# A change to a kernel

A Trainium2 kernel in Tile for eight cores. Each change is traced through the code before it is run; then its result is given, and at the end why.

## The inputs

From the reference program:

~~~python
kernel_name = 'mk_flamingo_gated_d1_seqx_r4_5b9086'
~~~

The reference program's inputs, by name, type and shape, before any split over the cores:

~~~text
x: bfloat16 [4, 512, 256]
ctx_1024: bfloat16 [4, 512, 256]
g_xattn: bfloat16 [1]
g_ffn: bfloat16 [1]
L0_xattn_Wq: bfloat16 [256, 256]
L0_xattn_bq: bfloat16 [256]
L0_xattn_Wk: bfloat16 [256, 256]
L0_xattn_bk: bfloat16 [256]
L0_xattn_Wv: bfloat16 [256, 256]
L0_xattn_bv: bfloat16 [256]
L0_xattn_Wo: bfloat16 [256, 256]
L0_xattn_bo: bfloat16 [256]
L0_ffn_q_node_w: bfloat16 [15, 256]
L0_ffn_q_node_b: bfloat16 [15]
L0_ffn_q_w1: bfloat16 [16, 256, 64]
L0_ffn_q_b1: bfloat16 [16, 64]
L0_ffn_q_w2: bfloat16 [16, 64, 256]
L0_ffn_q_b2: bfloat16 [16, 256]
L0_ffn_k_node_w: bfloat16 [15, 256]
L0_ffn_k_node_b: bfloat16 [15]
L0_ffn_k_w1: bfloat16 [16, 256, 64]
L0_ffn_k_b1: bfloat16 [16, 64]
L0_ffn_k_w2: bfloat16 [16, 64, 256]
L0_ffn_k_b2: bfloat16 [16, 256]
L0_ffn_v_node_w: bfloat16 [15, 256]
L0_ffn_v_node_b: bfloat16 [15]
L0_ffn_v_w1: bfloat16 [16, 256, 64]
L0_ffn_v_b1: bfloat16 [16, 64]
L0_ffn_v_w2: bfloat16 [16, 64, 256]
L0_ffn_v_b2: bfloat16 [16, 256]
~~~

## The kernel

This version passes the check below.

~~~python
from contextlib import ExitStack
import ml_dtypes
import numpy as np
import concourse.bass as bass
from concourse import mybir
from concourse.kernels.custom_comms.operand import DstId, get_peer_info, remote_transfer
from concourse.libnrt import PhysicalAddress, logical_to_physical_core_id
F32 = mybir.dt.float32
F16 = mybir.dt.float16
BF = mybir.dt.bfloat16
ACT = mybir.ActivationFunctionType
ALU = mybir.AluOpType
AX = mybir.AxisListType
BIG = 2.0**100
SHIFT = -16 * float(np.log(2.0))
NODE_POS = {"k": 0, "v": 32, "q": 64}
def input_shard_spec():
    b = ("core_a", "core_b")
    return {"x": (b, None, None), "ctx_1024": (b, None, None)}
def _tree_matrix():
    rows = np.zeros((16, 16), np.float32)
    for leaf in range(16):
        node = leaf + 15
        rights = 0
        while node > 0:
            parent = (node - 1) // 2
            right = node == 2 * parent + 2
            rows[parent, leaf] = 1.0 if right else -1.0
            rights += int(right)
            node = parent
        rows[15, leaf] = -rights
    return rows
def kernel(tc, ins, outs):
    nc = tc.nc
    out = outs[0]
    PE, V, S, G, SP = nc.tensor, nc.vector, nc.scalar, nc.gpsimd, nc.sync
    tree = _tree_matrix()
    bf = ml_dtypes.bfloat16
    def u16(m):
        return np.ascontiguousarray(m).view(np.uint16).reshape(128, -1)
    rm = np.zeros((128, 2), np.float32)
    for h in range(8):
        rm[16 * h : 16 * h + 16, h % 2] = 1.0
    c1 = np.concatenate([u16(np.eye(128).astype(bf)), u16(np.eye(128, dtype=np.float16)), u16(rm)], axis=1)
    c_1 = nc.inline_tensor(c1.view(bf), name="c_1")
    pl = np.zeros((128, 96), np.float16)
    nb = np.zeros((128, 2), bf)
    pm = np.zeros((96, 1024), bf)
    for n in NODE_POS.values():
        pl[n : n + 16, n : n + 16] = tree
        pl[n + 15, n + 16] = 1.0
        nb[n + 15] = 1.0
        pm[n : n + 16] = np.repeat(np.eye(16), 64, axis=1) * -BIG
    future = [np.arange(128)[:, None] > 2 * np.arange(64)[None, :] + p for p in range(2)]
    fm = (np.concatenate(future, axis=1) * -BIG).astype(bf)
    c2 = np.concatenate([u16(fm), u16(pl), u16(nb), u16(np.eye(128, dtype=np.float32))], axis=1)
    c_2 = nc.inline_tensor(c2.view(bf), name="c_2")
    c_pm = nc.inline_tensor(pm, name="c_pm")
    mk = np.zeros((2, 128, 256), np.float32)
    for p in range(2):
        mk[p] = np.where(np.arange(256)[None, :] <= 2 * np.arange(128)[:, None] + p, 0.0, -1e30)
    c_mask = nc.inline_tensor(mk, name="c_mask")
    with (
        tc.sbuf_pool(name="w", bufs=1) as W,
        tc.sbuf_pool(name="wk", bufs=2) as WK,
        tc.psum_pool(name="ps", bufs=3) as PS,
        tc.psum_pool(name="po", bufs=1) as PO,
    ):
        idle = W.tile([128, 512], BF, name="idle")
        warm = W.tile([128, 2], F32, name="warm")
        V.memset(warm[:], 0.0)
        V.memset(idle[:], 0.0)
        obank = PO.tile([128, 512], F32, name="obank")
        o_acc = obank[:, 0:272].rearrange("p (h d) -> p h d", h=16)
        V.memset(obank[:, 272:512], 0.0)
        par = V.snap(V.partition_id() % 2)
        kvpeer = W.tile([128, 2, 2, 256], F16, name="kvpeer")
        every = W.tile([128, 2, 8, 256], BF, name="every")
        def sb(shape, dt, name, src=None):
            t = W.tile(shape, dt, name=name)
            if src is not None:
                SP.dma_start(out=t[:], in_=src)
            return t
        wraw = {}
        def loadw(n, eng=SP):
            wraw[n] = W.tile([128, 2, 256], BF, name=n + "_raw")
            eng.dma_start(out=wraw[n][:], in_=ins["L0_xattn_" + n].rearrange("(t p) d -> p t d", p=128))
        S.activation(warm[:, 0:1], warm[:, 1:2], ACT.Exp)
        x2 = W.tile([128, 2, 512], BF, name="x2")
        S.dma_start(out=x2[:], in_=ins["x"][0].rearrange("(t q two) d -> q t (two d)", t=2, two=2))
        cs1 = sb([128, 260], BF, "cs1", c_1[:, :])
        idbf = cs1[:, 0:128]
        id16 = cs1[:, 128:256].bitcast(F16)
        rowm = cs1[:, 256:260].bitcast(F32)
        loadw("Wk")
        ctx_sb = W.tile([128, 4, 256], BF, name="ctx_sb")
        cv = ins["ctx_1024"][0].rearrange("(t p) d -> p t d", p=128)
        SP.dma_start(out=ctx_sb[:, 0:2], in_=cv[:, 0:2])
        loadw("Wq", S)
        bcb = W.tile([128, 4], BF, name="bcb")
        G.dma_start(out=bcb[:, 0:2], in_=ins["L0_xattn_bq"].rearrange("(t p) -> p t", p=128))
        G.dma_start(out=bcb[:, 2:4], in_=ins["L0_xattn_bk"].rearrange("(t p) -> p t", p=128))
        cs2 = sb([128, 482], BF, "cs2", c_2[:, :])
        pleaf = cs2[0:96, 128:224].bitcast(F16)
        nbc = cs2[0:96, 224:225]
        id32 = cs2[:, 226:482].bitcast(F32)
        loadw("Wv")
        SP.dma_start(out=ctx_sb[:, 2:4], in_=cv[:, 2:4])
        x_sb = W.tile([128, 2, 256], BF, name="x_sb")
        future = W.tile([128, 64], BF, name="future")
        nw_raw = W.tile([96, 256], BF, name="nw_raw")
        V.memset(nw_raw[:], 0.0)
        b2_s = W.tile([96, 3, 256], BF, name="b2_s")
        V.memset(b2_s[:], 0.0)
        V.memset(every[:, 0], 0.0)
        V.memset(every[:, 1, 0:4], 0.0)
        for r in range(4, 8, 2):
            S.copy(every[:, 1, r : r + 2], idle.rearrange("p (r d) -> p r d", r=2))
        w1, w2, w1raw = {}, {}, {}
        def load1(n):
            w1raw[n] = sb([128, 16, 128], BF, "w1r" + n, ins[f"L0_ffn_{n}_w1"].rearrange("l (p e) h -> p l (e h)", e=2))
            w1[n] = W.tile([128, 2, 16, 64], BF, name="w1" + n)
        def load2(n):
            w2[n] = sb([128, 8, 256], BF, "w2" + n, ins[f"L0_ffn_{n}_w2"].rearrange("(m l) h o -> (l h) m o", l=2))
        def loadb(i, n):
            o = NODE_POS[n]
            SP.dma_start(out=pm_s[o + 16 : o + 17, :], in_=ins[f"L0_ffn_{n}_b1"].rearrange("l h -> (l h)").unsqueeze(0))
            SP.dma_start(out=b2_s[o : o + 16, i, :], in_=ins[f"L0_ffn_{n}_b2"][:, :])
        bvb = sb([128, 256], BF, "bvb", ins["L0_xattn_bv"][:].unsqueeze(0).to_broadcast([128, 256]))
        gg = W.tile([128, 2], BF, name="gg")
        SP.dma_start(out=gg[:, 0:1], in_=ins["g_xattn"][:].unsqueeze(0).to_broadcast([128, 1]))
        loadw("Wo")
        bob = sb([128, 256], BF, "bob", ins["L0_xattn_bo"][:].unsqueeze(0).to_broadcast([128, 256]))
        load1("k")
        for n, o in NODE_POS.items():
            SP.dma_start(out=nw_raw[o : o + 15, :], in_=ins[f"L0_ffn_{n}_node_w"][:, :])
        load2("k")
        for n, o in NODE_POS.items():
            SP.dma_start(out=nbc[o : o + 15, :], in_=ins[f"L0_ffn_{n}_node_b"][:].unsqueeze(1))
        load1("v")
        pm_s = sb([96, 1024], BF, "pm_s", c_pm[:, :])
        loadb(0, "k")
        load2("v")
        loadb(1, "v")
        load1("q")
        load2("q")
        loadb(2, "q")
        SP.dma_start(out=gg[:, 1:2], in_=ins["g_ffn"][:].unsqueeze(0).to_broadcast([128, 1]))
        phalf = W.tile([128, 1], F32, name="phalf")
        G.memset(phalf[:], -0.5)
        shift = W.tile([128, 1], F32, name="shift")
        G.memset(shift[:], SHIFT)
        PT = [W.tile([128, 2 * t + 2, 16, 128], BF, name=f"PT{t}") for t in range(2)]
        for t in range(2):
            G.memset(PT[t][:, 2 * t + 1, :, 0:64], 0.0)
        V16 = W.tile([128, 4, 16, 17], F16, name="V16")
        nsel = W.tile([96, 2, 3, 128], F16, name="nsel")
        def ps(dt=F32, n=512):
            return PS.tile([128, n], dt, tag="m", name="m")
        def fill(n, w=128):
            for _ in range(n):
                PE.matmul(obank[:, 272 : 272 + w], lhsT=idle[:, 0:128], rhs=idle[:, 0:w], start=False, stop=True, skip_group_check=True)
        wT = {}
        def transw(n, copy):
            p = ps(BF, 1024)
            for dc in range(2):
                for oc in range(2):
                    PE.transpose(p[:, dc * 256 + oc * 128 : dc * 256 + (oc + 1) * 128], wraw[n][:, oc, dc * 128 : (dc + 1) * 128], idbf[:])
            wT[n] = W.tile([128, 2, 256], BF, name=n + "_T")
            copy(wT[n][:], p[:, 0:512].rearrange("p (a b) -> p a b", a=2))
        def layernorm(src, dst, t):
            st = WK.tile([128, 6], F32, name="st")
            ag = WK.tile([128, 2], F32, name="ag")
            rs = WK.tile([128, 1], F32, name="rs")
            V.bn_stats(st[:], src[:, t, :])
            V.bn_aggr(ag[:], st[:])
            V.tensor_scalar(rs[:], ag[:, 1:2], 1e-5, None, op0=ALU.add)
            G.tensor_tensor(rs[:], rs[:], phalf[:], op=ALU.pow)
            V.tensor_scalar(dst[:, t, :], src[:, t, :], ag[:, 0:1], rs[:, 0:1], op0=ALU.subtract, op1=ALU.mult)
        xn = W.tile([128, 2, 256], F16, name="xn")
        xst = W.tile([128, 2, 6], F32, name="xst")
        xag = W.tile([128, 2, 2], F32, name="xag")
        xrs = W.tile([128, 2], F32, name="xrs")
        bcol = W.tile([128, 4], F32, name="bcol")
        bqm = W.tile([128, 2, 2], F32, name="bqm")
        xnT = W.tile([128, 2, 256], F16, name="xnT")
        Q32 = W.tile([128, 2, 2, 256], F16, name="Q32")
        ctxT = W.tile([128, 2, 512], BF, name="ctxT")
        KT = W.tile([128, 2, 512], F16, name="KT")
        tg = W.tile([128, 2], F32, name="tg")
        xb = W.tile([128, 2, 256], F32, name="xb")
        tgbo = W.tile([128, 256], F32, name="tgbo")
        nbn = W.tile([96, 1], F32, name="nbn")
        def arrange(n, half):
            ls = slice(8 * half, 8 * half + 8)
            G.tensor_copy(w1[n][:, :, ls], w1raw[n][:, ls].rearrange("p l (e h) -> p e l h", e=2))
        def x_stats(t):
            V.bn_stats(xst[:, t], x2[:, t, bass.ds(par * 256, 256)])
            V.bn_aggr(xag[:, t], xst[:, t])
        def x_scale(t):
            V.tensor_scalar(xrs[:, t : t + 1], xag[:, t, 1:2], 1e-5, None, op0=ALU.add)
            G.tensor_tensor(xrs[:, t : t + 1], xrs[:, t : t + 1], phalf[:], op=ALU.pow)
        def x_norm(t):
            x_stats(t)
            x_scale(t)
        def x_apply(t):
            xt = x2[:, t, bass.ds(par * 256, 256)]
            V.tensor_scalar(xn[:, t, :], xt, xag[:, t, 0:1], xrs[:, t : t + 1], op0=ALU.subtract, op1=ALU.mult)
        def ctx_transpose(half):
            hs = slice(half * 256, half * 256 + 256)
            p = ps(BF, 1024)
            for dc in range(2):
                for t in range(2):
                    PE.transpose(p[:, dc * 256 + t * 128 : dc * 256 + (t + 1) * 128], ctx_sb[:, 2 * half + t, dc * 128 : (dc + 1) * 128], idbf[:])
            V.tensor_copy(ctxT[:, :, hs], p[:, 0:512].rearrange("p (a b) -> p a b", a=2))
        def keys(half, gs=(0, 1)):
            hs = slice(half * 256, half * 256 + 256)
            for g in gs:
                p = ps()
                for dc in range(2):
                    PE.matmul(p[:, 0:256], lhsT=wT["Wk"][:, dc, g * 128 : (g + 1) * 128], rhs=ctxT[:, dc, hs], start=dc == 0, stop=dc == 1)
                if half or g:
                    V.tensor_scalar(KT[:, g, hs], p[:, 0:256], bcol[:, 2 + g : 3 + g], None, op0=ALU.add)
                else:
                    S.activation(KT[:, g, hs], p[:, 0:256], ACT.Identity, bias=bcol[:, 2 + g : 3 + g])
        def qtrans(t):
            ts = slice(t * 128, (t + 1) * 128)
            p = ps(F16, 1024)
            for dc in range(2):
                PE.transpose(p[:, dc * 128 : (dc + 1) * 128], xn[:, t, dc * 128 : (dc + 1) * 128], id16[:])
            V.tensor_copy(xnT[:, :, ts], p[:, 0:256].rearrange("p (a b) -> p a b", a=2))
        def queries(t, g, on_act=False):
            ts = slice(t * 128, (t + 1) * 128)
            p = ps()
            for dc in range(2):
                PE.matmul(p[:, 0:128], lhsT=wT["Wq"][:, dc, g * 128 : (g + 1) * 128], rhs=xnT[:, dc, ts], start=dc == 0, stop=dc == 1)
            for hh in range(2):
                if on_act:
                    S.activation(Q32[:, g, hh, ts], p[:, 0:128], ACT.Identity, bias=bqm[:, hh, g : g + 1], scale=rowm[:, hh : hh + 1])
                else:
                    V.tensor_scalar(Q32[:, g, hh, ts], p[:, 0:128], bcol[:, g : g + 1], rowm[:, hh : hh + 1], op0=ALU.add, op1=ALU.mult)
        def vals(kbs):
            for kb in kbs:
                p = ps()
                for dc in range(2):
                    PE.matmul(p[:, 0:256], lhsT=ctxT[:, dc, kb * 128 : (kb + 1) * 128], rhs=wT["Wv"][:, dc, :], start=dc == 0, stop=dc == 1)
                V.tensor_tensor(V16[:, kb, :, 0:16], p[:, 0:256].rearrange("p (h d) -> p h d", h=16), bvb[:].rearrange("p (h d) -> p h d", h=16), op=ALU.add)
        idx = {"k": 0, "v": 1, "q": 2}
        O16 = W.tile([128, 2, 256], F16, name="O16")
        x1 = W.tile([128, 2, 256], F32, name="x1")
        z = W.tile([128, 2, 256], F32, name="z")
        zh = W.tile([128, 2, 2, 128], F16, name="zh")
        zl = W.tile([128, 2, 2, 128], F16, name="zl")
        sel = W.tile([96, 2, 128], F16, name="sel")
        nwT = W.tile([128, 2, 96], BF, name="nwT")
        def node_weights():
            p = ps(BF, 1024)
            nwv = nw_raw.rearrange("n (p e) -> n e p", e=2)
            for e in range(2):
                PE.transpose(p[:, e * 96 : (e + 1) * 96], nwv[:, e, :], idbf[0:96, 0:96])
            V.tensor_copy(nwT[:], p[:, 0:192].rearrange("p (a b) -> p a b", a=2))
        def heads(j):
            r, g, hh = j // 4, j // 2 % 2, j % 2
            return 8 * g + 2 * r + hh
        def score(t, kb, a, ST):
            q0 = 128 * t if kb < 2 * t + 1 else 128 * t + 64
            w = 128 * (t + 1) - q0
            diag = kb >= 2 * t
            s = ST.tile([128, 1024], F32, tag="st", name="st")
            for g in range(2):
                for i in range(2):
                    r = 2 * a + i
                    rs = slice(32 * r, 32 * r + 32)
                    c0 = i * 512 + g * 2 * w
                    PE.matmul(s[:, c0 : c0 + 2 * w], lhsT=KT[rs, g, kb * 128 : (kb + 1) * 128], rhs=Q32[rs, g, :, q0 : q0 + w], start=g == 0 or not diag, stop=not diag, skip_group_check=diag)
            halves = s.rearrange("p (i x) -> p i x", i=2)[:, :, 0 : 4 * w].rearrange("p i (h q) -> p i h q", h=4)
            for i in range(2 if diag else 0):
                PE.matmul(halves[:, i, :, 0:64], lhsT=idbf[:], rhs=future[:].unsqueeze(1).to_broadcast([128, 4, 64]), start=False, stop=True, skip_group_check=True)
            dst = PT[t][:, kb, 8 * a : 8 * a + 8, 128 - w : 128]
            S.activation(dst.rearrange("p (i h) q -> p i h q", i=2), halves, ACT.Exp, bias=shift[:, 0:1], scale=0.25)
        rcs = W.tile([128, 2, 16], F32, name="rcs")
        def normalize(t, o):
            V.reciprocal(rcs[:, t], o[:, :, 16])
            V.tensor_tensor(O16[:, t, :].rearrange("p (h d) -> p h d", h=16), o[:, :, 0:16], rcs[:, t].unsqueeze(2).to_broadcast([128, 16, 16]), op=ALU.mult)
        flag = W.tile([1, 1], mybir.dt.int32, name="flag")
        def guard():
            ge = WK.tile([128, 32], F32, name="ge")
            rv = rcs.rearrange("p t h -> p (t h)")
            V.tensor_scalar(ge[:], rv, 2.0**-110, None, op0=ALU.is_ge)
            V.scalar_tensor_tensor(ge[:], rv, 2.0**100, ge[:], op0=ALU.is_le, op1=ALU.mult)
            ok = WK.tile([128, 2], F32, name="ok")
            G.memset(ok[:, 1:2], 1.0)
            V.tensor_reduce(ok[:, 0:1], ge[:], axis=AX.X, op=ALU.min)
            yield
            p = ps()
            PE.matmul(p[0:1, 0:1], lhsT=ok[:, 0:1], rhs=ok[:, 1:2], start=True, stop=True)
            V.tensor_copy(flag[:], p[0:1, 0:1])
            yield
        def attend_with_max():
            masks = W.tile([128, 2, 256], F32, name="masks")
            S.dma_start(out=masks[:], in_=c_mask.rearrange("two q k -> q two k"))
            mask = W.tile([128, 256], F32, name="mask")
            V.tensor_copy(mask[:], masks[:, bass.ds(par, 1)].rearrange("q o k -> q (o k)"))
            quad = W.tile([128, 4], F32, name="quad")
            V.memset(quad[:], 0.0)
            for r in range(4):
                V.memset(quad[32 * r : 32 * r + 32, r : r + 1], 1.0)
            with tc.For_i(0, 16) as h:
                g, r, hh = h // 8, h % 8 // 2, h % 2
                qh = WK.tile([128, 256], F16, name="qh")
                qv = Q32.rearrange("p g h q -> p (g h) q")
                V.tensor_copy(qh[:], qv[:, bass.ds(g * 2 + hh, 1)].rearrange("p o q -> p (o q)"))
                m = WK.tile([128, 1], F32, name="mh")
                V.tensor_copy(m[:], quad[:, bass.ds(r, 1)])
                V.tensor_scalar(qh[:], qh[:], m[:, 0:1], None, op0=ALU.mult)
                kh = WK.tile([128, 512], F16, name="kh")
                V.tensor_copy(kh[:], KT[:, bass.ds(g, 1)].rearrange("p o k -> p (o k)"))
                vh = WK.tile([128, 4, 17], F16, name="vh")
                V.tensor_copy(vh[:], V16[:, :, bass.ds(h, 1)].rearrange("p k o d -> p k (o d)"))
                for t in range(2):
                    nk = 256 * (t + 1)
                    p = ps()
                    PE.matmul(p[:, 0:nk], lhsT=qh[:, t * 128 : (t + 1) * 128], rhs=kh[:, 0:nk], start=True, stop=True)
                    s = WK.tile([128, 512], F32, name="s")
                    if t:
                        V.tensor_copy(s[:, 0:256], p[:, 0:256])
                    V.tensor_tensor(s[:, nk - 256 : nk], p[:, nk - 256 : nk], mask[:], op=ALU.add)
                    mx = WK.tile([128, 1], F32, name="mx")
                    V.tensor_reduce(mx[:], s[:, 0:nk], axis=AX.X, op=ALU.max, negate=True)
                    nmx = WK.tile([128, 1], F32, name="nmx")
                    V.tensor_scalar(nmx[:], mx[:], 0.25, None, op0=ALU.mult)
                    P = WK.tile([128, 512], F16, name="P")
                    S.activation(P[:, 0:nk], s[:, 0:nk], ACT.Exp, bias=nmx[:, 0:1], scale=0.25)
                    pt = ps(F16, 1024)
                    for kb in range(nk // 128):
                        PE.transpose(pt[:, kb * 128 : (kb + 1) * 128], P[:, kb * 128 : (kb + 1) * 128], id16[:])
                    Pt = WK.tile([128, 512], F16, name="Pt")
                    S.copy(Pt[:, 0:nk], pt[:, 0:nk])
                    o = o_acc
                    for kb in range(nk // 128):
                        PE.matmul(o[:, 0, :], lhsT=Pt[:, kb * 128 : (kb + 1) * 128], rhs=vh[:, kb, :], start=kb == 0, stop=kb == nk // 128 - 1)
                    rc = WK.tile([128, 1], F32, name="rc")
                    V.reciprocal(rc[:], o[:, 0, 16:17])
                    V.tensor_scalar(O16[:, t, bass.ds(h * 16, 16)], o[:, 0, 0:16], rc[:, 0:1], None, op0=ALU.mult)
        def values(t, order):
            o = o_acc
            for n, kb in enumerate(order):
                for j in range(16):
                    PE.matmul(o[:, heads(j), :], lhsT=PT[t][:, kb, j, :], rhs=V16[:, kb, heads(j), :], start=n == 0 and j == 0, stop=n == len(order) - 1 and j == 15, skip_group_check=True)
                    if j % 8 == 7:
                        yield
            normalize(t, o)
            yield
        def project(t):
            yield 3
            OT = WK.tile([128, 2, 128], F16, name="OT")
            p = ps(F16, 1024)
            for dc in range(2):
                PE.transpose(p[:, dc * 128 : (dc + 1) * 128], O16[:, t, dc * 128 : (dc + 1) * 128], id16[:])
            V.tensor_copy(OT[:], p[:, 0:256].rearrange("p (a b) -> p a b", a=2))
            yield 2
            p = ps()
            for dc in range(2):
                PE.matmul(p[:, 0:256], lhsT=OT[:, dc, :], rhs=wT["Wo"][:, dc, :], start=dc == 0, stop=dc == 1)
            V.scalar_tensor_tensor(x1[:, t, :], p[:, 0:256], tg[:, 0:1], xb[:, t, :], op0=ALU.mult, op1=ALU.add)
            layernorm(x1, z, t)
            yield 9
            zv = z[:, t, :].rearrange("n (p e) -> n e p", e=2)
            p = ps()
            for e in range(2):
                PE.transpose(p[:, e * 128 : (e + 1) * 128], zv[:, e, :], id32[:])
            pz = p[:, 0:256].rearrange("p (a b) -> p a b", a=2)
            V.tensor_copy(zh[:, t], pz)
            V.tensor_tensor(zl[:, t], pz, zh[:, t], op=ALU.subtract)
            yield 3
            p = ps()
            for e in range(2):
                PE.matmul(p[0:96, 0:128], lhsT=nwT[:, e, :], rhs=zh[:, t, e, :], start=e == 0, stop=False)
            yield 2
            for e in range(2):
                PE.matmul(p[0:96, 0:128], lhsT=nwT[:, e, :], rhs=zl[:, t, e, :], start=False, stop=e == 1)
            bits = WK.tile([96, 128], F16, name="bits")
            V.tensor_scalar(bits[:], p[0:96, 0:128], nbn[:, 0:1], None, op0=ALU.is_ge)
            yield 2
            p = ps()
            PE.matmul(p[0:96, 0:128], lhsT=pleaf[:], rhs=bits[:], start=True, stop=True)
            for n, o in NODE_POS.items():
                V.tensor_scalar(nsel[o : o + 32, t, idx[n], :], p[o : o + 32, 0:128], 0.0, None, op0=ALU.not_equal)
            V.tensor_scalar(sel[:, t, :], p[0:96, 0:128], 0.0, None, op0=ALU.is_equal)
        KV2 = [W.tile([128, 2, 256], F16, name=f"KV2_{t}") for t in range(2)]
        Q2 = W.tile([128, 2, 2, 128], F16, name="Q2")
        evac = [0]
        def relu(dst, src):
            evac[0] += 1
            if evac[0] % 2:
                V.tensor_scalar(dst, src, 0.0, None, op0=ALU.max)
            else:
                S.activation(dst, src, ACT.Relu)
        hpool = []
        def hidden(n, t, hT):
            for half in range(2):
                p = hpool[0].tile([128, 512], F32, tag="h", name="h")
                for mm in range(4):
                    m = 4 * half + mm
                    sl = p[:, mm * 128 : (mm + 1) * 128]
                    for e in range(2):
                        PE.matmul(sl, lhsT=w1[n][:, e, 2 * m : 2 * m + 2, :].rearrange("p l h -> p (l h)"), rhs=zh[:, t, e, :], start=e == 0, stop=False)
                    PE.matmul(sl, lhsT=pm_s[:, m * 128 : (m + 1) * 128], rhs=nsel[:, t, idx[n], :], start=False, stop=True)
                    if mm == 3:
                        relu(hT[:, 4 * half : 4 * half + 4, :], p.rearrange("p (a b) -> p a b", a=4))
                    yield
        def leaves(n, t, hT):
            i = idx[n]
            p = ps()
            if n == "v":
                for m in range(8):
                    PE.matmul(p[:, 0:256], lhsT=hT[:, m, :], rhs=w2[n][:, m, :], start=m == 0, stop=False)
                    if m % 2:
                        yield
                PE.matmul(p[:, 0:256], lhsT=sel[:, t, :], rhs=b2_s[:, i, :], start=False, stop=True)
                V.tensor_copy(KV2[t][:, 1, :], p[:, 0:256])
            else:
                for oc in range(2):
                    sl = p[:, oc * 128 : (oc + 1) * 128]
                    for m in range(8):
                        PE.matmul(sl, lhsT=w2[n][:, m, oc * 128 : (oc + 1) * 128], rhs=hT[:, m, :], start=m == 0, stop=False)
                        if m % 4 == 3:
                            yield
                    PE.matmul(sl, lhsT=b2_s[:, i, oc * 128 : (oc + 1) * 128], rhs=sel[:, t, :], start=False, stop=True)
                if n == "k":
                    V.tensor_copy(KV2[t][:, 0, :], p[:, 0:256])
                else:
                    V.tensor_copy(Q2[:, t], p[:, 0:256].rearrange("p (a b) -> p a b", a=2))
        pend = [None]
        def second():
            if pend[0] is not None and next(pend[0], "end") == "end":
                pend[0] = None
        def pipeline(work, flush=True):
            for n, t, hT in work:
                g = hidden(n, t, hT)
                for c in range(8):
                    next(g)
                    if c == 7:
                        next(g, None)
                    yield
                    for _ in range(2 if c >= 4 else 0):
                        if pend[0] is not None:
                            second()
                            yield
                while pend[0] is not None:
                    second()
                    yield
                pend[0] = leaves(n, t, hT)
            while flush and pend[0] is not None:
                second()
                yield
        def new_hT():
            return WK.tile([128, 8, 128], F16, name="hT", bufs=6)
        def merge(main, side):
            for n in side:
                for _ in range(n):
                    next(main, None)
            for _ in main:
                pass
        fin = W.tile([128, 2, 256], BF, name="fin")
        hctx = ExitStack()
        with ExitStack() as comm:
            def send(to, mask_n, sem, src, dst_of):
                for arm in tc.SwitchCoreId([mybir.EngineType.Pool], n=128):
                    rank = arm.logical % 8
                    base = arm.logical - rank
                    peer = PhysicalAddress.from_phys(logical_to_physical_core_id(base + to(rank), arm.node_id_4, trn_type="TRN2"))
                    info = get_peer_info(arm.pa, peer)
                    eng = [e for e in range(16) if info.peer_dma_mask >> e & 1][:mask_n]
                    cc.remote_dma_fused(
                        [remote_transfer(dst_ids=[DstId(rid=peer.rid, pnc=peer.pnc)], dma_engine_mask=sum(1 << e for e in eng), remote_sem=cc.sems[sem].sem, src=src, dst=dst_of(rank))]
                    )
            with tc.manual_schedule(engines={mybir.EngineType.PE, mybir.EngineType.Activation, mybir.EngineType.DVE, mybir.EngineType.Pool}):
                fill(15, 240)
                transw("Wk", S.copy)
                x_norm(0)
                transw("Wq", S.copy)
                V.tensor_copy(bcol[:], bcb[:])
                for c in range(2):
                    V.tensor_scalar(bqm[:, c], bcol[:, 0:2], rowm[:, c : c + 1], None, op0=ALU.mult)
                x_stats(1)
                x_apply(0)
                x_scale(1)
                G.memset(V16[:, :, :, 16:17], 1.0)
                G.memset(nsel[:], 0.0)
                ctx_transpose(0)
                qtrans(0)
                V.tensor_copy(future[:], cs2[:, bass.ds(par * 64, 64)])
                transw("Wv", V.tensor_copy)
                x_apply(1)
                keys(0, (0,))
                queries(0, 0)
                queries(0, 1, True)
                keys(0, (1,))
                qtrans(1)
                S.activation(tg[:, 0:1], gg[:, 0:1], ACT.Tanh)
                fill(4)
                with tc.psum_pool(name="st", bufs=2) as ST:
                    v0, v1 = values(0, [0, 1]), values(1, [0, 1, 2, 3])
                    pj = project(0)
                    def go(g, n=1):
                        for _ in range(n):
                            next(g, None)
                    score(0, 0, 0, ST)
                    queries(1, 0)
                    queries(1, 1)
                    score(0, 0, 1, ST)
                    vals((0, 1))
                    fill(4)
                    score(0, 1, 0, ST)
                    V.tensor_copy(x_sb[:], x2[:, :, bass.ds(par * 256, 256)])
                    G.tensor_scalar(tgbo[:], bob[:], tg[:, 0:1], None, op0=ALU.mult)
                    for t in range(2):
                        G.tensor_tensor(xb[:, t, :], tgbo[:], x_sb[:, t, :], op=ALU.add)
                    arrange("k", 0)
                    arrange("k", 1)
                    ctx_transpose(1)
                    fill(2)
                    score(0, 1, 1, ST)
                    go(v0, 2)
                    score(1, 0, 0, ST)
                    keys(1)
                    transw("Wo", V.tensor_copy)
                    go(v0, 3)
                    score(1, 0, 1, ST)
                    fill(4)
                    node_weights()
                    vals((2,))
                    score(1, 1, 0, ST)
                    go(pj, 2)
                    fill(3)
                    go(pj)
                    G.tensor_scalar(nbn[:], nbc, -1.0, None, op0=ALU.mult)
                    cc = comm.enter_context(tc.collective(replica_groups=[list(range(8))], shared_outs=[kvpeer[:], every[:]], sems=4))
                    vals((3,))
                    score(1, 1, 1, ST)
                    go(v1, 2)
                    fill(6)
                    score(1, 2, 0, ST)
                    fill(6)
                    go(pj)
                    arrange("v", 0)
                    arrange("v", 1)
                    score(1, 2, 1, ST)
                    go(v1, 2)
                    go(pj)
                    fill(4)
                    score(1, 3, 0, ST)
                    go(pj)
                    fill(2)
                    go(v1, 2)
                    go(pj)
                    score(1, 3, 1, ST)
                    fill(6)
                    go(v1, 3)
                H = hctx.enter_context(tc.psum_pool(name="h", bufs=4))
                hpool.append(H)
                p1, gd = project(1), guard()
                def before():
                    yield next(p1)
                    step = next(p1)
                    next(gd)
                    yield step
                    next(p1)
                    S.activation(tg[:, 1:2], gg[:, 1:2], ACT.Tanh)
                    arrange("q", 0)
                    arrange("q", 1)
                    yield 4
                    next(gd)
                hk, hv = new_hT(), new_hT()
                merge(pipeline([("k", 0, hk), ("v", 0, hv)], flush=False), before())
            safe = nc.values_load(flag[0:1, 0:1], min_val=0, max_val=128)
            with tc.If(safe < 128):
                attend_with_max()
                for t in range(2):
                    again = project(t)
                    for _ in range(8 if t == 0 else 3):
                        next(again, None)
                for g in (hidden("k", 0, hk), leaves("k", 0, hk), hidden("v", 0, hv)):
                    for _ in g:
                        pass
            with tc.manual_schedule(engines={mybir.EngineType.PE, mybir.EngineType.Activation, mybir.EngineType.DVE, mybir.EngineType.Pool}):
                def after():
                    yield 1
                    for _ in range(3):
                        yield next(p1, 0)
                merge(pipeline([("q", 0, new_hT())], flush=False), after())
                for _ in p1:
                    pass
                for _ in pipeline([("k", 1, new_hT()), ("v", 1, new_hT())]):
                    pass
            hctx.close()
            send(lambda r: r ^ 1, 16, 0, KV2[0][:], lambda r: kvpeer[:, 0])
            send(lambda r: r ^ 1, 16, 1, KV2[1][:], lambda r: kvpeer[:, 1])
            cc.wait_inc(cc.sems[0], 16, acquire=[kvpeer[:, 0]])
            cc.wait_inc(cc.sems[1], 16, acquire=[kvpeer[:, 1]])
            kv = [KV2[0][:], KV2[1][:], kvpeer[:, 0], kvpeer[:, 1]]
            def softmax2(t):
                p = ps()
                for j in range(4):
                    for oc in range(2):
                        PE.matmul(p[:, j * 128 : (j + 1) * 128], lhsT=Q2[:, t, oc, :], rhs=kv[j][:, 0, oc * 128 : (oc + 1) * 128], start=oc == 0, stop=oc == 1)
                mx = WK.tile([128, 1], F32, name="mx2")
                V.tensor_reduce(mx[:], p[:], axis=AX.X, op=ALU.max, negate=True)
                nmx = WK.tile([128, 1], F32, name="nmx2")
                V.tensor_scalar(nmx[:], mx[:], 0.0625, None, op0=ALU.mult)
                P2 = WK.tile([128, 512], F16, name="P2")
                den = WK.tile([128, 1], F32, name="den2")
                S.activation(P2[:], p[:], ACT.Exp, bias=nmx[:, 0:1], scale=0.0625, accum_out=den[:, 0:1])
                yield
                pt = ps(F16, 1024)
                for j in range(4):
                    PE.transpose(pt[:, j * 128 : (j + 1) * 128], P2[:, j * 128 : (j + 1) * 128], id16[:])
                PT2 = WK.tile([128, 512], F16, name="PT2")
                for hh in range(2):
                    hs = slice(hh * 256, (hh + 1) * 256)
                    (V.tensor_copy if hh else S.copy)(PT2[:, hs], pt[:, hs])
                rs = WK.tile([128, 1], F32, name="rs2")
                V.reciprocal(rs[:], den[:])
                rt = WK.tile([128, 1], F32, name="rt2")
                V.tensor_tensor(rt[:], rs[:], tg[:, 1:2], op=ALU.mult)
                yield
                po = ps()
                for j in range(4):
                    PE.matmul(po[:, 0:256], lhsT=PT2[:, j * 128 : (j + 1) * 128], rhs=kv[j][:, 1, :], start=j == 0, stop=j == 3)
                V.scalar_tensor_tensor(fin[:, t, :], po[:, 0:256], rt[:, 0:1], x1[:, t, :], op0=ALU.mult, op1=ALU.add)
                yield
            with tc.manual_schedule(engines={mybir.EngineType.PE}), tc.psum_pool(name="h2", bufs=2) as H:
                hpool[0] = H
                s0, s1 = softmax2(0), softmax2(1)
                next(s0)
                for _ in pipeline([("q", 1, new_hT())]):
                    pass
                next(s1)
                next(s0)
                next(s0)
                next(s1)
                next(s1)
            ov = out.rearrange("b (t q two) d -> t q b (two d)", t=2, two=2)
            for t in range(2):
                send(lambda r: 0, 8, 2 + t, fin[:, t, :], lambda r: every[:, t, r, :])
            ov = out.rearrange("b (t q two) d -> t q b (two d)", t=2, two=2)
            for t in range(2):
                for arm in tc.SwitchCoreId([mybir.EngineType.Pool], n=128):
                    if arm.logical % 8 == 0:
                        cc.wait_inc(cc.sems[2 + t], 64, acquire=[every[:, t]])
                SP.dma_start(out=ov[t], in_=every[:, t].rearrange("q (b two) d -> q b (two d)", two=2))
~~~

## The check

Each version is built for the chip and then run in the instruction-level simulator with its race detector on. The run must end, and the outputs must be finite and agree with the reference within bounds. A version can fail by a data race, a semaphore race, a deadlock, NaN or inf, wrong values, a read of memory that it has not written, or a refusal by the build. The simulator fills memory that was never written with NaN and refuses most reads of bytes that still belong to an earlier tile. Tile gives a tile its slot at its first write; tiles of one tag take their slots in the order in which the code first writes them, while other ready work may be reordered; a deadlock over slots is found when the kernel is built. The race detector takes semaphore waits and drains, with what follows from them, as order. Queue order serves between TensorE's matmuls and transposes, except in the row-tile case below; on another engine it does not order a compute instruction's write after an earlier compute instruction's read, whatever the distance. It also counts as data races, when nothing orders them, two engines on one PSUM bank and 32-partition quadrant, reads included; two matmuls from different row tiles of one tiling mode into one bank and quadrant; and two Pool instructions in which different Q7 cores both read or both write the same 16 partitions, the cores being counted from each operand's start partition. A wait on an engine's compute instruction covers its earlier compute instructions. Most reads of SBUF or PSUM bytes last written under another tensor's name are refused, padding included.

## Change 1, to the kernel above

~~~diff
--- before.py
+++ after.py
@@ -176,7 +176,7 @@
             V.bn_aggr(ag[:], st[:])
             V.tensor_scalar(rs[:], ag[:, 1:2], 1e-5, None, op0=ALU.add)
             G.tensor_tensor(rs[:], rs[:], phalf[:], op=ALU.pow)
-            V.tensor_scalar(dst[:, t, :], src[:, t, :], ag[:, 0:1], rs[:, 0:1], op0=ALU.subtract, op1=ALU.mult)
+            return lambda: V.tensor_scalar(dst[:, t, :], src[:, t, :], ag[:, 0:1], rs[:, 0:1], op0=ALU.subtract, op1=ALU.mult)
         xn = W.tile([128, 2, 256], F16, name="xn")
         xst = W.tile([128, 2, 6], F32, name="xst")
         xag = W.tile([128, 2, 2], F32, name="xag")
@@ -363,8 +363,12 @@
             for dc in range(2):
                 PE.matmul(p[:, 0:256], lhsT=OT[:, dc, :], rhs=wT["Wo"][:, dc, :], start=dc == 0, stop=dc == 1)
             V.scalar_tensor_tensor(x1[:, t, :], p[:, 0:256], tg[:, 0:1], xb[:, t, :], op0=ALU.mult, op1=ALU.add)
-            layernorm(x1, z, t)
+            apply = layernorm(x1, z, t)
+            if t:
+                apply()
             yield 9
+            if not t:
+                apply()
             zv = z[:, t, :].rearrange("n (p e) -> n e p", e=2)
             p = ps()
             for e in range(2):
@@ -509,54 +513,52 @@
                     score(0, 0, 0, ST)
                     queries(1, 0)
                     queries(1, 1)
+                    V.tensor_copy(x_sb[:], x2[:, :, bass.ds(par * 256, 256)])
                     score(0, 0, 1, ST)
+                    fill(2)
+                    score(0, 1, 0, ST)
                     vals((0, 1))
-                    fill(4)
-                    score(0, 1, 0, ST)
-                    V.tensor_copy(x_sb[:], x2[:, :, bass.ds(par * 256, 256)])
                     G.tensor_scalar(tgbo[:], bob[:], tg[:, 0:1], None, op0=ALU.mult)
                     for t in range(2):
                         G.tensor_tensor(xb[:, t, :], tgbo[:], x_sb[:, t, :], op=ALU.add)
                     arrange("k", 0)
                     arrange("k", 1)
                     ctx_transpose(1)
-                    fill(2)
                     score(0, 1, 1, ST)
                     go(v0, 2)
+                    keys(1)
                     score(1, 0, 0, ST)
-                    keys(1)
-                    transw("Wo", V.tensor_copy)
+                    fill(4)
                     go(v0, 3)
                     score(1, 0, 1, ST)
-                    fill(4)
+                    transw("Wo", V.tensor_copy)
+                    go(pj, 2)
+                    score(1, 1, 0, ST)
+                    go(pj)
+                    vals((2, 3))
                     node_weights()
-                    vals((2,))
-                    score(1, 1, 0, ST)
-                    go(pj, 2)
-                    fill(3)
-                    go(pj)
                     G.tensor_scalar(nbn[:], nbc, -1.0, None, op0=ALU.mult)
                     cc = comm.enter_context(tc.collective(replica_groups=[list(range(8))], shared_outs=[kvpeer[:], every[:]], sems=4))
-                    vals((3,))
                     score(1, 1, 1, ST)
+                    fill(4)
                     go(v1, 2)
-                    fill(6)
                     score(1, 2, 0, ST)
-                    fill(6)
+                    fill(4)
                     go(pj)
                     arrange("v", 0)
                     arrange("v", 1)
                     score(1, 2, 1, ST)
                     go(v1, 2)
+                    fill(3)
                     go(pj)
-                    fill(4)
                     score(1, 3, 0, ST)
-                    go(pj)
-                    fill(2)
+                    fill(3)
                     go(v1, 2)
                     go(pj)
                     score(1, 3, 1, ST)
-                    fill(6)
+                    fill(3)
+                    go(pj)
+                    fill(3)
                     go(v1, 3)
                 H = hctx.enter_context(tc.psum_pool(name="h", bufs=4))
                 hpool.append(H)
~~~

### Trace

1. The hunks in order.
 - `layernorm` returns a lambda holding the last `V.tensor_scalar` instead of issuing it. Touches `st`, `ag`, `rs` (WK, 2 slots each) and the destination `z`.
 - `project` keeps that lambda as `apply`, calling it before `yield 9` when t=1 and after it when t=0. Touches `z[:, t]`.
 - The attention block moves the `x_sb` copy, `vals`, `keys(1)`, `transw("Wo", ...)`, `node_weights()`, `go(pj)` calls and `fill` counts. Touches PS tag `m` (3 slots), `obank`, ST tag `st` (2 slots), `V16`, `KT`, `wT["Wo"]`, `nwT`, `x_sb`.

2. The lambda and its captures. Does every caller of `layernorm` still get its final write? The only call is `apply = layernorm(x1, z, t)`; the x path uses `x_stats`, `x_scale` and `x_apply`. The lambda closes over this call's `ag`, `rs`, `t`, `src` and `dst`, which are locals and are not rebound. Operands are as before: `x1` F32 in SBUF, two [128,1] scalars both F32, `z` F32.

3. Slots of `ag` and `rs`. The t=0 deferral leaves them live from the third `next(pj)` to the fourth. Between these come `vals((2, 3))`, `node_weights`, `nbn`, the collective, `score(1, 1, 1)`, `fill(4)`, `go(v1, 2)`, `score(1, 2, 0)` and `fill(4)`. None of them allocates an `st`, `ag` or `rs` tile. The next `layernorm` is that of `p1`, after the fourth `next`. With two slots per tag nothing is overwritten or waited for in a circle.

4. Generator steps of `pj`. `project` yields at 3, 2, 9, 3, 2, 2 and then ends, so seven nexts are needed. The new block has `go(pj, 2)`, `go(pj)`, then single calls after `score(1, 2, 0)`, `score(1, 2, 1)`, `score(1, 3, 0)` and `score(1, 3, 1)`: 2+1+1+1+1+1 = 7. The seventh writes `nsel[..., 0 ...]` and `sel[:, 0]` inside the block, before `hidden("k", 0, hk)` reads `nsel`.

5. Is `z[:, 0]` written before its transpose? On the fourth `next`, `apply()` is issued first, then `PE.transpose(..., zv[:, e, :], id32[:])`. The Pool `pow` that it needs was issued on the third `next`. DVE then runs other work and waits for `rs` only at `apply`. Pool's instructions in the attention block up to `pow` are `tgbo`, `xb` and `arrange`, none of which needs `z`. No cycle arises.

6. t=1. `before()` advances `p1` three times, ending at `yield 9`, with `if t: apply()` already run. The fallback does `8 if t == 0 else 3` nexts. For t=0 the generator finishes, so `apply` runs at the fourth. For t=1 it stops at `yield 9` and has refreshed `z[:, 1]`, because the t=1 call comes before the yield. `p1` afterwards reads `z[:, 1, :]` in `after()`. A deferral for t=1 would have left the fallback's z stale or in another branch; the condition excludes that.

7. First values pass. `v0` has 2 kb × 2 yields plus one for `normalize`: 5 = 2 + 3. `go(v0, 2)` reads `PT[0][:, 0]` for all 16 j, written by `score(0, 0, 0)` and `score(0, 0, 1)`, and `V16[:, 0]`, from `vals((0, 1))`, which is now after `score(0, 1, 0)` but still before `go(v0, 2)`. Column 16 is from the earlier `G.memset(V16[:, :, :, 16:17], 1.0)`. `go(v0, 3)` reads kb=1, from `score(0, 1, 0)` and `score(0, 1, 1)`, both earlier. The masked first 64 columns come from the PT memset. These reads have their writers.

8. Second values pass. `v1` needs 8 + 1 = 9 nexts: 2+2+2+3. The first pair, after `score(1, 1, 1)`, reads kb=0. The second, after `score(1, 2, 1)`, reads kb=1. The third, after `score(1, 3, 0)`, reads kb=2, from `score(1, 2, *)`. The last, after `score(1, 3, 1)`, reads kb=3. `vals((2, 3))` precedes all of them, and its `ctxT[:, :, 256:512]` comes from `ctx_transpose(1)`, issued before `score(0, 1, 1)`.

9. `KT` half 1: `keys(1)` now sits before `score(1, 0, 0)`. Scores with kb 0 and 1 read columns 0:256, and kb 2 and 3 read columns 256:512, much later. Its `ctxT` half is ready by the previous step.

10. `transw("Wo", ...)` now stands after `score(1, 0, 1)` and directly before `go(pj, 2)`. The second `next` writes `OT` from `O16[:, 0]`, which `normalize` wrote in `go(v0, 3)`. The third reads `wT["Wo"]`, set by then. That `next` also reads `xb[:, 0]`, from Pool after `tgbo`; `x_sb` is now written before `score(0, 0, 1)`, from `x2`, which the DMA filled. `node_weights` precedes the fifth `next`, the first reader of `nwT`; `nbn` precedes the sixth, which makes `bits`.

11. PS slots. Could `m` tiles deadlock under a fixed order? The only tile held across a `go` is the logits tile, from the fifth `next` to the sixth. Between them come `score(1, 3, 0)`, `fill(3)` and `go(v1, 2)`, none of which calls `ps()`. Every other `m` tile is read out by the helper that made it, so the next allocation has its release earlier in code order.

12. ST and banks. The order of `score` calls is unchanged, (0,0,0), (0,0,1), (0,1,0), (0,1,1), (1,0,0) and so on, so slots alternate and each reuse waits for the earlier Exp. Within a tile the two row tiles r write different banks (`i * 512`). Pools total 3 + 1 + 4 = 8 banks, as in the passing code.

13. `obank`. `fill(4)` now falls between `go(v0, 2)` and `go(v0, 3)`. Does it damage the open sum? It uses `start=False` into columns 272 to 399. The Trainium skill's PSUM page says that a matmul without `first_mm` clears no bits and sets only its own columns' bits, so columns 0 to 271 keep their state. The operands are zeros over a memset area, so nothing becomes NaN. `normalize` reads the same bank, and Tile orders engine pairs on one bank of a tensor. `v1`'s first matmul overwrites `o_acc` only after that read.

14. Weighing. Each moved producer still precedes its consumer in the fixed program order, generator counts are complete, and no semaphore or send changes. The riskiest access is the deferred `z[:, 0]` write; the `apply()` before the `zv` transposes closes it, with `ag` and `rs` still live by step 3. The forecast is a pass.

Verdict before the run: it passes the check (chance of passing: 94 in 100).

### Result

The version passed the check.

## Why change 1 passed

A near version deadlocked:

~~~text
concourse.bass_interp.DeadlockException: Deadlock detected!
Tile ag_838 (needed by I-751, BassTileConditionalBlock from kernel.py::577) is waiting for a slot of tag 'ag' (without tag= or offset=, a tile's tag is its name) of pool 'wk' (bufs=2); only 1 of that tag's slots is held (by ag_666), but this control-flow block can't start until as many are free as its body uses.
If the tiles on a line above must be live at the same time, raise bufs= for their tag or give some of them another tag.
Core 0, ins I-959, InstMatmult from kernel.py::408 deadlocked waiting for instruction I-848, InstTensorCopy from kernel.py::374 to complete in instruction I-959
[cut]
~~~

From that version to this one:

~~~diff
--- before.py
+++ after.py
@@ -365,6 +365,9 @@
             V.scalar_tensor_tensor(x1[:, t, :], p[:, 0:256], tg[:, 0:1], xb[:, t, :], op0=ALU.mult, op1=ALU.add)
             apply = layernorm(x1, z, t)
+            if t:
+                apply()
             yield 9
-            apply()
+            if not t:
+                apply()
             zv = z[:, t, :].rearrange("n (p e) -> n e p", e=2)
             p = ps()
~~~

The easiest place to break was the t=1 layernorm across the `tc.If(safe < 128)` block. `before()` takes three nexts of `p1`, so `p1` pauses at `yield 9`. `after()` resumes it only behind the If. The lines `if t:` and `apply()` before that yield let the t=1 `ag` and `rs` be read for the last time before the If, so their slots can be released.

In the near version the bare `apply()` stood after `yield 9` for every t. One `ag` tile therefore stayed live over the If, its reader being traced behind it and reading `x1[:, 1]`, which `project(1)` in the If body rewrites. The If body calls `project(t)` for t = 0 and 1, so it writes two `ag` tiles, and WK has `bufs=2`. The message states the deciding rule: "this control-flow block can't start until as many are free as its body uses". It counts one slot held, by `ag_666`, which is the `p1` tile, the only earlier `ag` whose reader is traced behind the If; with two needed and one free, the block waits for a reader that comes after it.

The t=0 deferral is harmless: `pj` makes its fourth `next`, and so runs `apply()`, inside the block before the If. In the fallback the t=0 `apply()` also runs inside the body.

On a chip. No chip run of this version is shown, and a pass in the simulator leaves that open.

The trace in hindsight. The forecast was right. Step 6 decided it: the t=1 call comes before the yield. It justified the condition by stale z and "in another branch", and did not name the slot count that the near version met.

Step 3 is true of this version but incomplete: it says "With two slots per tag nothing is overwritten or waited for in a circle", but it considered only the next `layernorm` "of `p1`". The If body writes two more `ag` tiles and must find both slots free before it starts. That holds here because both earlier `ag` tiles are finished by then. Its "None of them allocates an `st`, `ag` or `rs` tile" is true of the pool WK only, since `score` allocates a tile of tag `st` from the pool ST.

The seven nexts of `pj`, five of `v0` and nine of `v1` recount correctly. The result settles the order of the moved scores, values and `vals` in the simulator only.

To carry over. When a change defers the last read of a pooled tile across a generator's yield, check whether that yield spans a control-flow block. By the message on `ag`, the block can't start until as many of that tag's slots are free as its body uses.
